# A change to a kernel

A Trainium2 kernel in raw Bass. Each change is traced through the code before it is run; then its result is given, and at the end why.

## The inputs

From the reference program:

~~~python
kernel_name = 'mk_rec_standalone_d1_rec_r8_9dac78'
~~~

The reference program's inputs, by name, type and shape:

~~~text
r_cont_feats: float32 [2048, 13]
r_cat_feats: int32 [2048, 26]
L0_rec_bias: float32 [1]
L0_rec_cat_t1: float32 [26, 12500]
L0_rec_cat_t2: float32 [26, 12500, 64]
L0_rec_cont_t1: float32 [13]
L0_rec_cont_t2: float32 [13, 64]
L0_rec_W1: float32 [2496, 1024]
L0_rec_b1: float32 [1024]
L0_rec_g1: float32 [1024]
L0_rec_be1: float32 [1024]
L0_rec_W2: float32 [1024, 512]
L0_rec_b2: float32 [512]
L0_rec_g2: float32 [512]
L0_rec_be2: float32 [512]
L0_rec_W3: float32 [512, 1]
L0_rec_b3: float32 [1]
~~~

## The kernel

This version passes the check below. Parts that the changes do not touch are left out, as marked.

~~~python
from contextlib import ExitStack
import concourse.bass as bass
from concourse import mybir
BATCH, CAT, CONT, VOCAB, DIM = 2048, 26, 13, 12500, 64
H1, H2 = 1024, 512
P = 128
EPS = 1e-5
TILES = BATCH // P
BT = 2
BLOCKS = TILES // BT
BC = BT * P
KT = CAT // 2
ROW = DIM + 1
PAIR = 2 * ROW
GROUPS = [(0, 4), (4, 8), (8, KT)]
C1 = H1 // P
C2 = H2 // P
ACC_BANKS = C1 * BC // 512
XT = 4
TP = 3
CONT_KT = -(-CONT // 2)
NB2 = 512
N2 = BATCH // NB2
EMPTY = 1
NORM_PARTS = [(0, 2), (2, C1)]
FM_STEPS = 8
PAR = 3 * C1 + 4 * C2 + 2
def build(nc, table, cat, cont_t, cont_tab, cont_diag, w1, w2, params, out):
    f32, f32r = mybir.dt.float32, mybir.dt.float32r
    i32, bf16 = mybir.dt.int32, mybir.dt.bfloat16
    ACT, ALU, AX = mybir.ActivationFunctionType, mybir.AluOpType, mybir.AxisListType
    ds = bass.ds
    base = -(-nc.sbuf_base // 32) * 32
    cursor = [base]
    def place(name, shape, dtype, size=4):
        n = size
        for d in shape[1:]:
            n *= d
        t = nc.alloc_sbuf_tensor_at(name, shape, dtype, offset=cursor[0])
        cursor[0] += -(-n // 32) * 32
        assert cursor[0] <= nc.sbuf_usable_end, (name, cursor[0])
        return t
    w1hi_at = cursor[0]
    w1hi = place("w1hi", [P, KT, H1], f32r)
    w1lo_at = cursor[0]
    w1lo = place("w1lo", [P, KT, H1], f32r)
    h1 = place("h1", [P, C1, BATCH], f32)
    emb = place("emb", [P, BT, KT * PAIR], f32)
    xhi = place("xhi", [P, XT, BC], f32r)
    xlo = place("xlo", [P, XT, BC], f32r)
    m_sb = place("m_sb", [CONT, H1], f32)
    cont_sb = place("cont_sb", [CONT, BC], f32)
    cont_sq = place("cont_sq", [CONT, BC], f32)
    ctab = place("ctab", [CONT, ROW], f32)
    ctab_sq = place("ctab_sq", [CONT, DIM], f32)
# ... lines 56 to 60 left out
    ident = place("ident", [P, P], f32)
    par = place("par", [P, PAR], f32)
# ... lines 63 to 75 left out
    stats1 = place("stats1", [P, C1, BLOCKS, 6], f32)
    mv1 = place("mv1", [P, C1, 2], f32)
    bn1 = place("bn1", [P, 5, C1], f32)
# ... lines 79 to 82 left out
    hhi = nc.alloc_sbuf_tensor_at("hhi", [P, C1, NB2], f32r, offset=w1hi_at + 4 * kt_bytes)
    hlo = nc.alloc_sbuf_tensor_at("hlo", [P, C1, NB2], f32r, offset=w1lo_at + 8 * kt_bytes)
    hfull = nc.alloc_sbuf_tensor_at("hfull", [P, 2, NB2], f32, offset=w1hi_at + 8 * kt_bytes)
# ... lines 86 to 89 left out
    fm = place("fm", [P, TILES], f32)
    stats2 = place("stats2", [P, C2, N2, 6], f32)
    mv2 = place("mv2", [P, C2, 2], f32)
    bn2 = place("bn2", [P, 5, C2], f32)
    zsum = place("zsum", [P, TILES], f32)
    prob = place("prob", [P, TILES, 2], f32)
    zpart = place("zpart", [P, TILES], f32)
    W2RAW_KT, W2LO_KT = 3, 7
    raw = h1[:, :, :].rearrange("p c (s n) -> p (c s) n", n=H1)
    RAW_SLOTS = C1 * BATCH // H1
    def raw_slot(k):
        return CONT_KT + k if k < RAW_SLOTS - CONT_KT else k - (RAW_SLOTS - CONT_KT)
    STD, RSTD, SCALE, MEAN_SCALE, SHIFT = range(5)
    b1, g1, be1 = (par[:, i * C1:(i + 1) * C1] for i in range(3))
    b2, g2, be2, w3 = (par[:, 3 * C1 + i * C2:3 * C1 + (i + 1) * C2] for i in range(4))
    bias_col, b3_col = par[:, PAR - 2:PAR - 1], par[:, PAR - 1:PAR]
    with ExitStack() as ctx:
        bank = [ctx.enter_context(nc.psum_tensor(f"bank{i}", [P, 512], f32)) for i in range(8)]
        acc = [bank[c * BC // 512][:, c * BC % 512:c * BC % 512 + BC] for c in range(C1)]
        tp = [bank[ACC_BANKS + i][:, 0:BC] for i in range(TP)]
        misc = bank[7][:, 0:BT * 128].rearrange("p (j c) -> p j c", j=BT)
        def sem(name):
            return ctx.enter_context(nc.semaphore(name))
        idx_in, par_in, diag_in, ctab_in = sem("idx_in"), sem("par_in"), sem("diag_in"), sem("ctab_in")
        wc_in = sem("wc_in")
        raw_in = [sem(f"raw_in{k}") for k in range(KT)]
        cont_in = sem("cont_in")
        off_made, ident_zero, ident_made = sem("off_made"), sem("ident_zero"), sem("ident_made")
        idx_step = sem("idx_step")
        idx_ready = [sem(f"idx_ready{g}") for g in range(len(GROUPS))]
        gathered = [sem(f"gathered{k}") for k in range(KT)]
        group_open = sem("group_open")
        m_done, m_ready = sem("m_done"), sem("m_ready")
        cnorm_ready, cont_sq_ready, cont_used = sem("cnorm_ready"), sem("cont_sq_ready"), sem("cont_used")
        w1hi_ready, w1_ready = sem("w1hi_ready"), sem("w1_ready")
        transposed, xhi_ready = sem("transposed"), sem("xhi_ready")
        split_done = [sem(f"split_done{s}") for s in range(TP)]
        x_used = [sem(f"x_used{s}") for s in range(XT)]
        acc_full = sem("acc_full")
# ... lines 129 to 133 left out
        stats1_done, mean1_ready = sem("stats1_done"), sem("mean1_ready")
        std1_ready, norm1_ready = sem("std1_ready"), sem("norm1_ready")
# ... lines 136 to 138 left out
        h_high, h_full, h_split = sem("h_high"), sem("h_full"), sem("h_split")
        h_used = [sem(f"h_used{k}") for k in range(C1 - 1)]
        acc2_full, acc2_free = sem("acc2_full"), sem("acc2_free")
        stats2_done, mean2_ready = sem("stats2_done"), sem("mean2_ready")
        std2_ready, norm2_ready = sem("std2_ready"), sem("norm2_ready")
        fin_step = sem("fin_step")
        out2_ready, u_ready = sem("out2_ready"), sem("u_ready")
        z_transposed, z_ready, prob_ready, neg_ready = (
            sem("z_transposed"), sem("z_ready"), sem("prob_ready"), sem("neg_ready"))
        out_done = sem("out_done")
        TP_USES = [len(range(s, KT, TP)) for s in range(TP)]
        X_USES = [len(range(s, KT - 1, XT)) for s in range(XT)]
        def bank2(n, m):
            return bank[(n + 1) % 2 * C2 + m][:, :]
        W2HI_AT = {8: (0, 1), 9: (2, 3), 10: (4, 5), 11: (6, 7)}
# ... lines 154 to 156 left out
        def _(sp):
# ... lines 158 to 163 left out
            for k in range(KT):
                if k == RAW_SLOTS - CONT_KT:
                    sp.wait_ge(m_done, 1)
                sp.dma_start(raw[:, raw_slot(k), :], w1[k * P:(k + 1) * P, :]).then_inc(raw_in[k], 16)
            with sp.Fori(0, BLOCKS) as b:
                sp.wait_ge(cont_used, b + EMPTY)
                sp.dma_start(cont_sb[:, :], cont_t[:, ds(b * BC, BC)]).then_inc(cont_in, 16)
            s = W2RAW_KT % XT
            sp.wait_ge(x_used[s], X_USES[s] * (BLOCKS - 1) + W2RAW_KT // XT + 1 + EMPTY)
            for k in range(C1):
                sp.dma_start(w2raw[:, k, :], w2[k * P:(k + 1) * P, :]).then_inc(w2_in, 16)
            sp.wait_ge(neg_ready, 1)
            sp.wait_ge(prob_ready, 1)
# ... lines 177 to 202 left out
        def _(act):
            act.dma_start(diag[:, :], cont_diag).then_inc(diag_in, 16)
            act.dma_start(ctab[:, :], cont_tab).then_inc(ctab_in, 16)
            act.dma_start(par[:, :], params).then_inc(par_in, 16)
            for free in (*squared, *acc_free):
                act.sem_inc(free, EMPTY)
            act.wait_ge(ctab_in, 16)
            nc.scalar.activation(ctab_sq[:, :], ctab[:, 0:DIM], ACT.Square,
                                 accum_out=cnorm[:, :]).then_inc(cnorm_ready, 1)
            for k in range(KT):
                act.wait_ge(raw_in[k], 16)
                nc.scalar.activation(w1hi[:, k, :], raw[:, raw_slot(k), :], ACT.Copy).then_inc(w1hi_ready, 1)
                if k == 3:
                    act.wait_ge(m_done, 1)
                    for half in range(2):
                        nc.scalar.activation(m_sb[:, half * 512:(half + 1) * 512], bank[half][0:CONT, :],
                                             ACT.Copy).then_inc(m_ready, 1)
            act.wait_ge(par_in, 16)
            def x_high(b, k):
                s = k % XT
                act.wait_ge(transposed, b * KT + (k + 1))
                if k == 0:
                    act.wait_ge(acc_full, ACC_BANKS * b + EMPTY)
                else:
                    act.wait_ge(x_used[s], X_USES[s] * b + (k // XT + EMPTY))
                nc.scalar.activation(xhi[:, s, :], tp[k % TP], ACT.Copy).then_inc(xhi_ready, 1)
            def square(b, g):
                k0, k1 = GROUPS[g]
                for j in range(BT):
                    rows = emb[:, j, :].rearrange("p (k c) -> p k c", c=PAIR)[:, k0:k1, 1:1 + P]
                    if j:
                        act.wait_ge(squared[g], BT * b + (j + EMPTY))
                    elif g:
                        act.wait_ge(squared[g - 1], BT * b + (BT + EMPTY))
                    else:
                        act.wait_ge(squared[-1], BT * b + EMPTY)
                    nc.scalar.activation(
                        junk[:, 0:(k1 - k0) * P].rearrange("p (k c) -> p k c", c=P), rows, ACT.Square,
                        accum_out=esq[:, ds(b * BT + j, 1), g]).then_inc(squared[g], 1)
            def sums_out(b, m):
                act.wait_ge(acc_full, b * ACC_BANKS + (m + 1 + EMPTY))
                for c in (2 * m, 2 * m + 1):
                    done = nc.scalar.activation(h1[:, c, ds(b * BC, BC)], acc[c], ACT.Identity,
                                                bias=b1[:, c:c + 1])
                done.then_inc(acc_free[m], 1)
            def cont_squares(b):
                act.wait_ge(cont_in, 16 * (b + 1))
                nc.scalar.activation(cont_sq[:, :], cont_sb[:, :], ACT.Square).then_inc(cont_sq_ready, 1)
            with act.Fori(0, BLOCKS - 1) as b:
                cont_squares(b)
                for g, (k0, k1) in enumerate(GROUPS):
# ... lines 254 to 271 left out
            def std(bn, mv, lo, hi, mean_ready, std_ready):
                act.wait_ge(mean_ready, hi)
                nc.scalar.activation(bn[:, STD, lo:hi], mv[:, lo:hi, 1], ACT.Sqrt,
                                     bias=eps[:, :]).then_inc(std_ready, 1)
            def hidden(n, k):
                i = n * C1 + k
                src = h1[:, k, n * NB2:(n + 1) * NB2]
                shift, scale = bn1[:, SHIFT, k:k + 1], bn1[:, SCALE, k:k + 1]
                if n >= 1:
                    if k < C1 - 1:
                        act.wait_ge(h_used[k], n)
                    else:
                        act.wait_ge(acc2_full, n * C2)
                nc.scalar.activation(hhi[:, k, :], src, ACT.Relu, bias=shift, scale=scale).then_inc(h_high, 1)
                if i >= 2:
                    act.wait_ge(h_split, i - 1)
                nc.scalar.activation(hfull[:, i % 2, :], src, ACT.Relu, bias=shift,
                                     scale=scale).then_inc(h_full, 1)
            def sums2_out(n, m):
                act.wait_ge(acc2_full, n * C2 + m + 1)
                nc.scalar.activation(h1[:, m, n * NB2:(n + 1) * NB2], bank2(n, m), ACT.Identity,
                                     bias=b2[:, m:m + 1]).then_inc(acc2_free, 1)
            early = NORM_PARTS[0][1]
            sums_out(b, 0)
            sums_out(b, 1)
            std(bn1, mv1, *NORM_PARTS[0], mean1_ready, std1_ready)
            act.wait_ge(norm1_ready, 1)
            for k in range(early):
                hidden(0, k)
            sums_out(b, 2)
            sums_out(b, 3)
            std(bn1, mv1, *NORM_PARTS[1], mean1_ready, std1_ready)
            act.wait_ge(norm1_ready, 2)
            for k in range(early, C1):
                hidden(0, k)
            square(b, len(GROUPS) - 1)
            for n in range(1, N2):
                for k in range(C1):
                    hidden(n, k)
                for m in range(C2):
                    sums2_out(n - 1, m)
            for m in range(C2):
                sums2_out(N2 - 1, m)
                std(bn2, mv2, m, m + 1, mean2_ready, std2_ready)
                act.wait_ge(norm2_ready, m + 1)
                for n in range(N2):
                    x = h1[:, m, n * NB2:(n + 1) * NB2]
                    nc.scalar.activation(x, x, ACT.Relu, bias=bn2[:, SHIFT, m:m + 1],
                                         scale=bn2[:, SCALE, m:m + 1]).then_inc(out2_ready, 1)
            nc.scalar.activation(warm[:, :], eps[:, :], ACT.Sigmoid)
            act.wait_ge(z_ready, 1)
            nc.scalar.activation(prob[:, :, 1], zsum[:, :], ACT.Sigmoid).then_inc(prob_ready, 1)
        @block.vector
        def _(dve):
            for free in (*summed, *split_done, misc_read, fm_step):
                dve.sem_inc(free, EMPTY)
            nc.vector.memset(eps[:, :], EPS).then_inc(eps_ready, 1)
            count = [0]
            def counted(ins):
                count[0] += 1
                ins.then_inc(idx_step, 1)
                dve.wait_ge(idx_step, count[0])
# ... lines 334 to 365 left out
            def group_sum(b, g):
                k0, k1 = GROUPS[g]
                rows = emb[:, :, :].rearrange("p j (k c) -> p j c k", c=PAIR)[:, :, :, k0:k1]
                nc.vector.tensor_reduce(part[:, g, :].rearrange("p (j c) -> p j c", c=PAIR), rows,
                                        AX.X, ALU.add).then_inc(summed[g], 1)
            def keep_misc(b):
                dve.wait_ge(misc_full, b + 1)
                nc.vector.tensor_copy(misc_sb[:, :, :], misc[:, :, 0:ROW + 1]).then_inc(misc_read, 1)
            def fm_terms(b):
                def done_steps(n):
                    dve.wait_ge(fm_step, FM_STEPS * b + (n + EMPTY))
# ... lines 377 to 400 left out
            def stats(b, m):
                dve.wait_ge(acc_free[m], b + (1 + EMPTY))
                for c in (2 * m, 2 * m + 1):
                    nc.vector.bn_stats(stats1[:, c, ds(b, 1), :].rearrange("p b s -> p (b s)"),
                                       h1[:, c, ds(b * BC, BC)]).then_inc(stats1_done, 1)
# ... lines 406 to 432 left out
            def chained(ins):
                steps[0] += 1
                ins.then_inc(norm_step, 1)
                dve.wait_ge(norm_step, steps[0])
            def norm(bn, mv, g, be, lo, hi, std_ready, part_no, norm_ready):
                dve.wait_ge(std_ready, part_no + 1)
                chained(nc.vector.reciprocal(bn[:, RSTD, lo:hi], bn[:, STD, lo:hi]))
                chained(nc.vector.tensor_tensor(bn[:, SCALE, lo:hi], g[:, lo:hi], bn[:, RSTD, lo:hi], ALU.mult))
                chained(nc.vector.tensor_tensor(bn[:, MEAN_SCALE, lo:hi], mv[:, lo:hi, 0],
                                                bn[:, SCALE, lo:hi], ALU.mult))
                nc.vector.tensor_tensor(bn[:, SHIFT, lo:hi], be[:, lo:hi], bn[:, MEAN_SCALE, lo:hi],
                                        ALU.subtract).then_inc(norm_ready, 1)
            def norm1(part_no):
                lo, hi = NORM_PARTS[part_no]
                dve.wait_ge(stats1_done, C1 * b + hi)
                for c in range(lo, hi):
                    nc.vector.bn_aggr(mv1[:, c, :],
                                      stats1[:, c, :, :].rearrange("p b s -> p (b s)")).then_inc(mean1_ready, 1)
                dve.wait_ge(mean1_ready, hi)
                norm(bn1, mv1, g1, be1, lo, hi, std1_ready, part_no, norm1_ready)
            def h_low(n, k):
                i = n * C1 + k
                dve.wait_ge(h_full, i + 1)
                nc.vector.tensor_tensor(hlo[:, k, :], hfull[:, i % 2, :], hhi[:, k, :].bitcast(f32),
                                        ALU.subtract).then_inc(h_split, 1)
            def statistics2(n, m):
                dve.wait_ge(acc2_free, n * C2 + m + 1)
                nc.vector.bn_stats(stats2[:, m, n, :],
                                   h1[:, m, n * NB2:(n + 1) * NB2]).then_inc(stats2_done, 1)
            early = NORM_PARTS[0][1]
            stats(b, 0)
            norm1(0)
            stats(b, 1)
            for k in range(early):
                h_low(0, k)
            stats(b, 2)
            stats(b, 3)
            norm1(1)
            for k in range(early, C1):
                h_low(0, k)
            group_sum(b, len(GROUPS) - 1)
            fm_terms(b)
            dve.wait_ge(fm_step, FM_STEPS * BLOCKS + EMPTY)
            for g in range(len(GROUPS)):
                dve.wait_ge(squared[g], BT * BLOCKS + EMPTY)
# ... lines 478 to 484 left out
                    h_low(n, k)
                for m in range(C2):
                    statistics2(n - 1, m)
            def z_sum(n):
                dve.wait_ge(z_transposed, n + 1)
                t0, t1 = n * NB2 // P, (n + 1) * NB2 // P
                chained(nc.vector.tensor_reduce(zpart[:, t0:t1],
                                                bank[C2 + n][:, :].rearrange("p (t c) -> p t c", c=P),
                                                AX.X, ALU.add))
            for m in range(C2):
                statistics2(N2 - 1, m)
                dve.wait_ge(stats2_done, (N2 - 1) * C2 + m + 1)
                nc.vector.bn_aggr(mv2[:, m, :],
                                  stats2[:, m, :, :].rearrange("p n s -> p (n s)")).then_inc(mean2_ready, 1)
                dve.wait_ge(mean2_ready, m + 1)
                norm(bn2, mv2, g2, be2, m, m + 1, std2_ready, m, norm2_ready)
                for n in range(N2):
                    cols = slice(n * NB2, (n + 1) * NB2)
                    u, x, w = h1[:, 0, cols], h1[:, m, cols], w3[:, m:m + 1]
                    dve.wait_ge(out2_ready, m * N2 + n + 1)
                    if m == 0:
                        nc.vector.tensor_scalar(u, x, w, None, ALU.mult).then_inc(u_ready, 1)
                    else:
                        dve.wait_ge(u_ready, (m - 1) * N2 + n + 1)
                        nc.vector.scalar_tensor_tensor(out=u, in0=x, scalar=w, in1=u, op0=ALU.mult,
                                                       op1=ALU.add).then_inc(u_ready, 1)
                    if m == C2 - 1 and n >= 1:
                        z_sum(n - 1)
            z_sum(N2 - 1)
            nc.vector.tensor_tensor(zsum[:, :], zpart[:, :], fm[:, :], ALU.add).then_inc(z_ready, 1)
            dve.wait_ge(prob_ready, 1)
            nc.vector.tensor_scalar(prob[:, :, 0], prob[:, :, 1], -1.0, 1.0, ALU.mult, ALU.add).then_inc(neg_ready, 1)
        @block.tensor
        def _(pe):
# ... lines 519 to 529 left out
            pe.wait_ge(ident_made, 1)
            pe.wait_ge(ctab_in, 16)
            pe.wait_ge(cnorm_ready, 1)
            pe.wait_ge(m_ready, 2)
            with pe.Fori(0, BLOCKS) as b:
                def transpose(k):
                    s = k % TP
                    pe.wait_ge(gathered[k], 16 * 2 * BT * (b + 1))
                    pe.wait_ge(split_done[s], TP_USES[s] * b + (k // TP + EMPTY))
                    for j in range(BT):
                        done = nc.tensor.transpose(tp[s][:, j * P:(j + 1) * P],
                                                   emb[:, j, k * PAIR + 1:k * PAIR + 1 + P], ident[:, :])
                    done.then_inc(transposed, 1)
                def multiply(k):
                    s = k % XT
                    pe.wait_ge(split_done[k % TP], TP_USES[k % TP] * b + (k // TP + 1 + EMPTY))
                    pe.wait_ge(w1_ready, k + 1)
                    last = k == KT - 1
                    for c in range(C1):
                        cols = slice(c * P, (c + 1) * P)
                        for n, (w, x) in enumerate(((w1hi, xhi), (w1hi, xlo), (w1lo, xhi))):
                            done = nc.tensor.matmul(acc[c], w[:, k, cols], x[:, s, :], start=False,
                                                    stop=(last and n == 2), skip_group_check=True)
                        if last and c % 2:
                            done.then_inc(acc_full, 1)
                    if not last:
                        done.then_inc(x_used[s], 1)
                transpose(0)
                pe.wait_ge(cont_in, 16 * (b + 1))
                pe.wait_ge(misc_read, b + EMPTY)
                pe.wait_ge(cont_sq_ready, b + 1)
                for j in range(BT):
                    cols = slice(j * P, (j + 1) * P)
                    nc.tensor.matmul(misc[:, j, 0:ROW], cont_sb[:, cols], ctab[:, :], start=True, stop=True)
                    done = nc.tensor.matmul(misc[:, j, ROW:ROW + 1], cont_sq[:, cols], cnorm[:, :],
                                            start=True, stop=True)
                done.then_inc(misc_full, 1)
                for c in range(C1):
                    if c % 2 == 0:
                        pe.wait_ge(acc_free[c // 2], b + EMPTY)
                    done = nc.tensor.matmul(acc[c], m_sb[:, c * P:(c + 1) * P], cont_sb[:, :],
                                            start=(c % 2 == 0), stop=False, skip_group_check=True)
                done.then_inc(cont_used, 1)
                for k in range(1, KT):
                    transpose(k)
                    multiply(k - 1)
                multiply(KT - 1)
            terms = ((w2hi, hhi), (w2lo, hhi), (w2hi, hlo))
            def products(n, k, m, which):
                cols = slice(m * P, (m + 1) * P)
                for i in which:
                    w, x = terms[i]
                    done = nc.tensor.matmul(bank2(n, m), w[:, k, cols], x[:, k, :],
                                            start=(k == 0 and i == 0), stop=(k == C1 - 1 and i == 2))
                if k == C1 - 1 and i == 2:
                    done.then_inc(acc2_full, 1)
                return done
# ... lines 587 to 604 left out
            for m in range(C2):
                for k in range(C1):
                    if m == 0:
                        pe.wait_ge(h_split, n * C1 + k + 1)
                    products(n, k, m, (0, 1, 2))
            for n in range(N2):
                pe.wait_ge(u_ready, (C2 - 1) * N2 + n + 1)
                for t in range(NB2 // P):
                    done = nc.tensor.transpose(bank[C2 + n][:, t * P:(t + 1) * P],
                                               h1[:, 0, n * NB2 + t * P:n * NB2 + (t + 1) * P], ident[:, :])
                done.then_inc(z_transposed, 1)
def kernel(**inputs):
    import numpy as np
    import concourse.bacc as bacc
    from concourse.bass_utils import run_bass_kernel_spmd
    x = {k.replace("L0_rec_", ""): np.asarray(v) for k, v in inputs.items()}
    table = np.empty((CAT, VOCAB, ROW), np.float32)
    table[0::2, :, 0], table[0::2, :, 1:] = x["cat_t1"][0::2], x["cat_t2"][0::2]
    table[1::2, :, DIM], table[1::2, :, :DIM] = x["cat_t1"][1::2], x["cat_t2"][1::2]
    cat = np.ascontiguousarray(x["r_cat_feats"].reshape(P, TILES * CAT))
    cont_t = np.ascontiguousarray(x["r_cont_feats"].reshape(P, TILES, CONT).transpose(2, 1, 0).reshape(CONT, BATCH))
    cont_tab = np.concatenate([x["cont_t2"], x["cont_t1"][:, None]], axis=1)
    cont_diag = np.zeros((P, CONT_KT, CONT), np.float32)
    for f in range(CONT):
        cont_diag[(f % 2) * DIM:(f % 2 + 1) * DIM, f // 2, f] = x["cont_t2"][f]
    cols = [x[n].reshape(-1, P).T for n in ("b1", "g1", "be1", "b2", "g2", "be2", "W3")]
    cols += [np.broadcast_to(x[n].reshape(1, 1), (P, 1)) for n in ("bias", "b3")]
    arrays = {
        "table": table.reshape(CAT * VOCAB, ROW), "cat": cat, "cont_t": cont_t, "cont_tab": cont_tab,
        "cont_diag": cont_diag.reshape(P, CONT_KT * CONT), "w1": x["W1"], "w2": x["W2"],
        "params": np.concatenate(cols, axis=1),
    }
    arrays = {f"in_{k}": np.ascontiguousarray(v) for k, v in arrays.items()}
    nc = bacc.Bacc("TRN2", target_bir_lowering=False, num_devices=1)
    args = [nc.dram_tensor(k, v.shape, mybir.dt.from_np(v.dtype), kind="ExternalInput").ap()
            for k, v in arrays.items()]
    out = nc.dram_tensor("out", (BATCH, 2), mybir.dt.float32, kind="ExternalOutput").ap()
    build(nc, *args, out.rearrange("(p t) c -> p (t c)", p=P))
    r = run_bass_kernel_spmd(nc, [arrays], core_ids=[0])
    return r.results[0]["out"]
~~~

## The check

Each version is built for the chip and then run in the instruction-level simulator with its race detector on. The run must end, and the outputs must be finite and agree with the reference within bounds. A version can fail by a data race, a semaphore race, a deadlock, NaN or inf, wrong values, a read of memory that it has not written, or a refusal by the build. The simulator fills memory that was never written with NaN and refuses most reads of bytes that still belong to an earlier tile. The race detector takes semaphore waits and drains, with what follows from them, as order. Queue order serves between TensorE's matmuls and transposes, except in the row-tile case below; on another engine it does not order a compute instruction's write after an earlier compute instruction's read, whatever the distance. It also counts as data races, when nothing orders them, two engines on one PSUM bank and 32-partition quadrant, reads included; two matmuls from different row tiles of one tiling mode into one bank and quadrant; and two Pool instructions in which different Q7 cores both read or both write the same 16 partitions, the cores being counted from each operand's start partition. A wait on an engine's compute instruction covers its earlier compute instructions. Most reads of SBUF or PSUM bytes last written under another tensor's name are refused, padding included.

## Change 1, to the kernel above

~~~diff
--- before.py
+++ after.py
@@ -22,10 +22,11 @@
 NB2 = 512
 N2 = BATCH // NB2
 EMPTY = 1
-NORM_PARTS = [(0, 2), (2, C1)]
+NORM_PARTS = [(0, 1), (1, 2), (2, 4), (4, 6), (6, 8)]
 FM_STEPS = 8
-PAR = 3 * C1 + 4 * C2 + 2
-def build(nc, table, cat, cont_t, cont_tab, cont_diag, w1, w2, params, out):
+PAR = 2 * C1 + 4 * C2 + 2
+CROWS = CONT + 1
+def build(nc, table, cat, cont_t, cont_tab, cont_diag, w1, w2, b1_row, params, out):
     f32, f32r = mybir.dt.float32, mybir.dt.float32r
     i32, bf16 = mybir.dt.int32, mybir.dt.bfloat16
     ACT, ALU, AX = mybir.ActivationFunctionType, mybir.AluOpType, mybir.AxisListType
@@ -48,8 +49,8 @@
     emb = place("emb", [P, BT, KT * PAIR], f32)
     xhi = place("xhi", [P, XT, BC], f32r)
     xlo = place("xlo", [P, XT, BC], f32r)
-    m_sb = place("m_sb", [CONT, H1], f32)
-    cont_sb = place("cont_sb", [CONT, BC], f32)
+    m_sb = place("m_sb", [CROWS, H1], f32)
+    cont_sb = place("cont_sb", [CROWS, BC], f32)
     cont_sq = place("cont_sq", [CONT, BC], f32)
     ctab = place("ctab", [CONT, ROW], f32)
     ctab_sq = place("ctab_sq", [CONT, DIM], f32)
@@ -93,25 +94,27 @@
     bn2 = place("bn2", [P, 5, C2], f32)
     zsum = place("zsum", [P, TILES], f32)
     prob = place("prob", [P, TILES, 2], f32)
-    zpart = place("zpart", [P, TILES], f32)
+    ones = place("ones", [P, 1], f32)
+    out_shift = place("out_shift", [P, 1], f32)
     W2RAW_KT, W2LO_KT = 3, 7
     raw = h1[:, :, :].rearrange("p c (s n) -> p (c s) n", n=H1)
     RAW_SLOTS = C1 * BATCH // H1
     def raw_slot(k):
         return CONT_KT + k if k < RAW_SLOTS - CONT_KT else k - (RAW_SLOTS - CONT_KT)
     STD, RSTD, SCALE, MEAN_SCALE, SHIFT = range(5)
-    b1, g1, be1 = (par[:, i * C1:(i + 1) * C1] for i in range(3))
-    b2, g2, be2, w3 = (par[:, 3 * C1 + i * C2:3 * C1 + (i + 1) * C2] for i in range(4))
+    g1, be1 = (par[:, i * C1:(i + 1) * C1] for i in range(2))
+    b2, g2, be2, w3 = (par[:, 2 * C1 + i * C2:2 * C1 + (i + 1) * C2] for i in range(4))
     bias_col, b3_col = par[:, PAR - 2:PAR - 1], par[:, PAR - 1:PAR]
     with ExitStack() as ctx:
         bank = [ctx.enter_context(nc.psum_tensor(f"bank{i}", [P, 512], f32)) for i in range(8)]
         acc = [bank[c * BC // 512][:, c * BC % 512:c * BC % 512 + BC] for c in range(C1)]
         tp = [bank[ACC_BANKS + i][:, 0:BC] for i in range(TP)]
+        z = bank[4][:, 0:TILES]
         misc = bank[7][:, 0:BT * 128].rearrange("p (j c) -> p j c", j=BT)
         def sem(name):
             return ctx.enter_context(nc.semaphore(name))
         idx_in, par_in, diag_in, ctab_in = sem("idx_in"), sem("par_in"), sem("diag_in"), sem("ctab_in")
-        wc_in = sem("wc_in")
+        wc_in, b1_in, cont_ones = sem("wc_in"), sem("b1_in"), sem("cont_ones")
         raw_in = [sem(f"raw_in{k}") for k in range(KT)]
         cont_in = sem("cont_in")
         off_made, ident_zero, ident_made = sem("off_made"), sem("ident_zero"), sem("ident_made")
@@ -143,8 +146,9 @@
         std2_ready, norm2_ready = sem("std2_ready"), sem("norm2_ready")
         fin_step = sem("fin_step")
         out2_ready, u_ready = sem("out2_ready"), sem("u_ready")
-        z_transposed, z_ready, prob_ready, neg_ready = (
-            sem("z_transposed"), sem("z_ready"), sem("prob_ready"), sem("neg_ready"))
+        ones_ready, shift_ready, own_step = sem("ones_ready"), sem("shift_ready"), sem("own_step")
+        z_done, z_ready, prob_ready, neg_ready = (
+            sem("z_done"), sem("z_ready"), sem("prob_ready"), sem("neg_ready"))
         out_done = sem("out_done")
         TP_USES = [len(range(s, KT, TP)) for s in range(TP)]
         X_USES = [len(range(s, KT - 1, XT)) for s in range(XT)]
@@ -165,9 +169,10 @@
                 if k == RAW_SLOTS - CONT_KT:
                     sp.wait_ge(m_done, 1)
                 sp.dma_start(raw[:, raw_slot(k), :], w1[k * P:(k + 1) * P, :]).then_inc(raw_in[k], 16)
+            sp.wait_ge(cont_ones, 1)
             with sp.Fori(0, BLOCKS) as b:
                 sp.wait_ge(cont_used, b + EMPTY)
-                sp.dma_start(cont_sb[:, :], cont_t[:, ds(b * BC, BC)]).then_inc(cont_in, 16)
+                sp.dma_start(cont_sb[0:CONT, :], cont_t[:, ds(b * BC, BC)]).then_inc(cont_in, 16)
             s = W2RAW_KT % XT
             sp.wait_ge(x_used[s], X_USES[s] * (BLOCKS - 1) + W2RAW_KT // XT + 1 + EMPTY)
             for k in range(C1):
@@ -204,6 +209,7 @@
             act.dma_start(diag[:, :], cont_diag).then_inc(diag_in, 16)
             act.dma_start(ctab[:, :], cont_tab).then_inc(ctab_in, 16)
             act.dma_start(par[:, :], params).then_inc(par_in, 16)
+            act.dma_start(m_sb[CONT:CROWS, :], b1_row).then_inc(b1_in, 16)
             for free in (*squared, *acc_free):
                 act.sem_inc(free, EMPTY)
             act.wait_ge(ctab_in, 16)
@@ -215,7 +221,7 @@
                 if k == 3:
                     act.wait_ge(m_done, 1)
                     for half in range(2):
-                        nc.scalar.activation(m_sb[:, half * 512:(half + 1) * 512], bank[half][0:CONT, :],
+                        nc.scalar.activation(m_sb[0:CONT, half * 512:(half + 1) * 512], bank[half][0:CONT, :],
                                              ACT.Copy).then_inc(m_ready, 1)
             act.wait_ge(par_in, 16)
             def x_high(b, k):
@@ -242,12 +248,14 @@
             def sums_out(b, m):
                 act.wait_ge(acc_full, b * ACC_BANKS + (m + 1 + EMPTY))
                 for c in (2 * m, 2 * m + 1):
-                    done = nc.scalar.activation(h1[:, c, ds(b * BC, BC)], acc[c], ACT.Identity,
-                                                bias=b1[:, c:c + 1])
+                    done = nc.scalar.activation(h1[:, c, ds(b * BC, BC)], acc[c], ACT.Copy)
                 done.then_inc(acc_free[m], 1)
+            def last_sums_out(m):
+                act.wait_ge(stats1_done, C1 * (BLOCKS - 1) + 2 * m + 2)
+                sums_out(BLOCKS - 1, m)
             def cont_squares(b):
                 act.wait_ge(cont_in, 16 * (b + 1))
-                nc.scalar.activation(cont_sq[:, :], cont_sb[:, :], ACT.Square).then_inc(cont_sq_ready, 1)
+                nc.scalar.activation(cont_sq[:, :], cont_sb[0:CONT, :], ACT.Square).then_inc(cont_sq_ready, 1)
             with act.Fori(0, BLOCKS - 1) as b:
                 cont_squares(b)
                 for g, (k0, k1) in enumerate(GROUPS):
@@ -273,51 +281,82 @@
                 act.wait_ge(mean_ready, hi)
                 nc.scalar.activation(bn[:, STD, lo:hi], mv[:, lo:hi, 1], ACT.Sqrt,
                                      bias=eps[:, :]).then_inc(std_ready, 1)
-            def hidden(n, k):
-                i = n * C1 + k
+            def std1(part_no):
+                std(bn1, mv1, *NORM_PARTS[part_no], mean1_ready, std1_ready)
+            def hidden_high(n, k):
                 src = h1[:, k, n * NB2:(n + 1) * NB2]
-                shift, scale = bn1[:, SHIFT, k:k + 1], bn1[:, SCALE, k:k + 1]
                 if n >= 1:
                     if k < C1 - 1:
                         act.wait_ge(h_used[k], n)
                     else:
                         act.wait_ge(acc2_full, n * C2)
-                nc.scalar.activation(hhi[:, k, :], src, ACT.Relu, bias=shift, scale=scale).then_inc(h_high, 1)
+                nc.scalar.activation(hhi[:, k, :], src, ACT.Relu, bias=bn1[:, SHIFT, k:k + 1],
+                                     scale=bn1[:, SCALE, k:k + 1]).then_inc(h_high, 1)
+            def hidden_full(n, k):
+                i = n * C1 + k
                 if i >= 2:
                     act.wait_ge(h_split, i - 1)
-                nc.scalar.activation(hfull[:, i % 2, :], src, ACT.Relu, bias=shift,
-                                     scale=scale).then_inc(h_full, 1)
+                nc.scalar.activation(hfull[:, i % 2, :], h1[:, k, n * NB2:(n + 1) * NB2], ACT.Relu,
+                                     bias=bn1[:, SHIFT, k:k + 1],
+                                     scale=bn1[:, SCALE, k:k + 1]).then_inc(h_full, 1)
             def sums2_out(n, m):
-                act.wait_ge(acc2_full, n * C2 + m + 1)
+                act.wait_ge(stats2_done, n * C2 + m + 1)
                 nc.scalar.activation(h1[:, m, n * NB2:(n + 1) * NB2], bank2(n, m), ACT.Identity,
                                      bias=b2[:, m:m + 1]).then_inc(acc2_free, 1)
-            early = NORM_PARTS[0][1]
-            sums_out(b, 0)
-            sums_out(b, 1)
-            std(bn1, mv1, *NORM_PARTS[0], mean1_ready, std1_ready)
+            std1(0)
             act.wait_ge(norm1_ready, 1)
-            for k in range(early):
-                hidden(0, k)
-            sums_out(b, 2)
-            sums_out(b, 3)
-            std(bn1, mv1, *NORM_PARTS[1], mean1_ready, std1_ready)
+            hidden_high(0, 0)
+            std1(1)
+            hidden_full(0, 0)
             act.wait_ge(norm1_ready, 2)
-            for k in range(early, C1):
-                hidden(0, k)
+            hidden_high(0, 1)
+            hidden_full(0, 1)
+            std1(2)
+            last_sums_out(0)
+            act.wait_ge(norm1_ready, 3)
+            hidden_high(0, 2)
+            hidden_full(0, 2)
+            last_sums_out(1)
+            std1(3)
+            hidden_high(0, 3)
+            hidden_full(0, 3)
+            act.wait_ge(norm1_ready, 4)
+            hidden_high(0, 4)
+            hidden_full(0, 4)
+            std1(4)
+            last_sums_out(2)
+            hidden_high(0, 5)
+            hidden_full(0, 5)
+            last_sums_out(3)
+            act.wait_ge(norm1_ready, 5)
+            for k in range(6, C1):
+                hidden_high(0, k)
+                hidden_full(0, k)
             square(b, len(GROUPS) - 1)
             for n in range(1, N2):
                 for k in range(C1):
-                    hidden(n, k)
+                    hidden_high(n, k)
+                    hidden_full(n, k)
                 for m in range(C2):
                     sums2_out(n - 1, m)
-            for m in range(C2):
+            def out2(m, n):
+                x = h1[:, m, n * NB2:(n + 1) * NB2]
+                nc.scalar.activation(x, x, ACT.Relu, bias=bn2[:, SHIFT, m:m + 1],
+                                     scale=bn2[:, SCALE, m:m + 1]).then_inc(out2_ready, 1)
+            for m in range(C2 - 1):
+                std(bn2, mv2, m, m + 1, mean2_ready, std2_ready)
                 sums2_out(N2 - 1, m)
-                std(bn2, mv2, m, m + 1, mean2_ready, std2_ready)
                 act.wait_ge(norm2_ready, m + 1)
                 for n in range(N2):
-                    x = h1[:, m, n * NB2:(n + 1) * NB2]
-                    nc.scalar.activation(x, x, ACT.Relu, bias=bn2[:, SHIFT, m:m + 1],
-                                         scale=bn2[:, SCALE, m:m + 1]).then_inc(out2_ready, 1)
+                    out2(m, n)
+            m = C2 - 1
+            std(bn2, mv2, m, m + 1, mean2_ready, std2_ready)
+            act.wait_ge(norm2_ready, m + 1)
+            for n in range(1, N2 - 1):
+                out2(m, n)
+            act.wait_ge(shift_ready, 1)
+            nc.scalar.activation(h1[:, m, (N2 - 1) * NB2:], bank2(N2 - 1, m), ACT.Relu, bias=out_shift[:, :],
+                                 scale=bn2[:, SCALE, m:m + 1]).then_inc(out2_ready, 1)
             nc.scalar.activation(warm[:, :], eps[:, :], ACT.Sigmoid)
             act.wait_ge(z_ready, 1)
             nc.scalar.activation(prob[:, :, 1], zsum[:, :], ACT.Sigmoid).then_inc(prob_ready, 1)
@@ -326,6 +365,7 @@
             for free in (*summed, *split_done, misc_read, fm_step):
                 dve.sem_inc(free, EMPTY)
             nc.vector.memset(eps[:, :], EPS).then_inc(eps_ready, 1)
+            nc.vector.memset(cont_sb[:, :], 1.0).then_inc(cont_ones, 1)
             count = [0]
             def counted(ins):
                 count[0] += 1
@@ -434,42 +474,66 @@
                 steps[0] += 1
                 ins.then_inc(norm_step, 1)
                 dve.wait_ge(norm_step, steps[0])
-            def norm(bn, mv, g, be, lo, hi, std_ready, part_no, norm_ready):
+            def norm(bn, mv, bias, g, be, lo, hi, std_ready, part_no, norm_ready):
                 dve.wait_ge(std_ready, part_no + 1)
                 chained(nc.vector.reciprocal(bn[:, RSTD, lo:hi], bn[:, STD, lo:hi]))
                 chained(nc.vector.tensor_tensor(bn[:, SCALE, lo:hi], g[:, lo:hi], bn[:, RSTD, lo:hi], ALU.mult))
-                chained(nc.vector.tensor_tensor(bn[:, MEAN_SCALE, lo:hi], mv[:, lo:hi, 0],
-                                                bn[:, SCALE, lo:hi], ALU.mult))
+                if bias is None:
+                    chained(nc.vector.tensor_tensor(bn[:, MEAN_SCALE, lo:hi], mv[:, lo:hi, 0],
+                                                    bn[:, SCALE, lo:hi], ALU.mult))
+                else:
+                    chained(nc.vector.scalar_tensor_tensor(
+                        out=bn[:, MEAN_SCALE, lo:hi], in0=mv[:, lo:hi, 0], scalar=bias[:, lo:hi],
+                        in1=bn[:, SCALE, lo:hi], op0=ALU.add, op1=ALU.mult))
                 nc.vector.tensor_tensor(bn[:, SHIFT, lo:hi], be[:, lo:hi], bn[:, MEAN_SCALE, lo:hi],
                                         ALU.subtract).then_inc(norm_ready, 1)
+            def last_stats(c):
+                dve.wait_ge(acc_full, b * ACC_BANKS + (c // 2 + 1 + EMPTY))
+                nc.vector.bn_stats(stats1[:, c, b, :], acc[c]).then_inc(stats1_done, 1)
+            def mean1(c):
+                dve.wait_ge(stats1_done, C1 * b + c + 1)
+                nc.vector.bn_aggr(mv1[:, c, :],
+                                  stats1[:, c, :, :].rearrange("p b s -> p (b s)")).then_inc(mean1_ready, 1)
             def norm1(part_no):
                 lo, hi = NORM_PARTS[part_no]
-                dve.wait_ge(stats1_done, C1 * b + hi)
-                for c in range(lo, hi):
-                    nc.vector.bn_aggr(mv1[:, c, :],
-                                      stats1[:, c, :, :].rearrange("p b s -> p (b s)")).then_inc(mean1_ready, 1)
                 dve.wait_ge(mean1_ready, hi)
-                norm(bn1, mv1, g1, be1, lo, hi, std1_ready, part_no, norm1_ready)
+                norm(bn1, mv1, None, g1, be1, lo, hi, std1_ready, part_no, norm1_ready)
             def h_low(n, k):
                 i = n * C1 + k
                 dve.wait_ge(h_full, i + 1)
                 nc.vector.tensor_tensor(hlo[:, k, :], hfull[:, i % 2, :], hhi[:, k, :].bitcast(f32),
                                         ALU.subtract).then_inc(h_split, 1)
             def statistics2(n, m):
-                dve.wait_ge(acc2_free, n * C2 + m + 1)
-                nc.vector.bn_stats(stats2[:, m, n, :],
-                                   h1[:, m, n * NB2:(n + 1) * NB2]).then_inc(stats2_done, 1)
-            early = NORM_PARTS[0][1]
-            stats(b, 0)
+                dve.wait_ge(acc2_full, n * C2 + m + 1)
+                nc.vector.bn_stats(stats2[:, m, n, :], bank2(n, m)).then_inc(stats2_done, 1)
+            last_stats(0)
+            mean1(0)
+            last_stats(1)
             norm1(0)
-            stats(b, 1)
-            for k in range(early):
+            mean1(1)
+            last_stats(2)
+            last_stats(3)
+            norm1(1)
+            mean1(2)
+            mean1(3)
+            h_low(0, 0)
+            h_low(0, 1)
+            norm1(2)
+            last_stats(4)
+            last_stats(5)
+            mean1(4)
+            mean1(5)
+            h_low(0, 2)
+            last_stats(6)
+            last_stats(7)
+            mean1(6)
+            mean1(7)
+            norm1(3)
+            h_low(0, 3)
+            norm1(4)
+            for k in range(4, C1):
                 h_low(0, k)
-            stats(b, 2)
-            stats(b, 3)
-            norm1(1)
-            for k in range(early, C1):
-                h_low(0, k)
+            nc.vector.memset(ones[:, :], 1.0).then_inc(ones_ready, 1)
             group_sum(b, len(GROUPS) - 1)
             fm_terms(b)
             dve.wait_ge(fm_step, FM_STEPS * BLOCKS + EMPTY)
@@ -485,33 +549,41 @@
                     h_low(n, k)
                 for m in range(C2):
                     statistics2(n - 1, m)
-            def z_sum(n):
-                dve.wait_ge(z_transposed, n + 1)
-                t0, t1 = n * NB2 // P, (n + 1) * NB2 // P
-                chained(nc.vector.tensor_reduce(zpart[:, t0:t1],
-                                                bank[C2 + n][:, :].rearrange("p (t c) -> p t c", c=P),
-                                                AX.X, ALU.add))
-            for m in range(C2):
-                statistics2(N2 - 1, m)
+            def weighted(m, n):
+                cols = slice(n * NB2, (n + 1) * NB2)
+                u, x, w = h1[:, 0, cols], h1[:, m, cols], w3[:, m:m + 1]
+                if m == 0:
+                    nc.vector.tensor_scalar(u, x, w, None, ALU.mult).then_inc(u_ready, 1)
+                else:
+                    dve.wait_ge(u_ready, (m - 1) * N2 + n + 1)
+                    nc.vector.scalar_tensor_tensor(out=u, in0=x, scalar=w, in1=u, op0=ALU.mult,
+                                                   op1=ALU.add).then_inc(u_ready, 1)
+            def mean2(m):
                 dve.wait_ge(stats2_done, (N2 - 1) * C2 + m + 1)
                 nc.vector.bn_aggr(mv2[:, m, :],
                                   stats2[:, m, :, :].rearrange("p n s -> p (n s)")).then_inc(mean2_ready, 1)
                 dve.wait_ge(mean2_ready, m + 1)
-                norm(bn2, mv2, g2, be2, m, m + 1, std2_ready, m, norm2_ready)
-                for n in range(N2):
-                    cols = slice(n * NB2, (n + 1) * NB2)
-                    u, x, w = h1[:, 0, cols], h1[:, m, cols], w3[:, m:m + 1]
-                    dve.wait_ge(out2_ready, m * N2 + n + 1)
-                    if m == 0:
-                        nc.vector.tensor_scalar(u, x, w, None, ALU.mult).then_inc(u_ready, 1)
-                    else:
-                        dve.wait_ge(u_ready, (m - 1) * N2 + n + 1)
-                        nc.vector.scalar_tensor_tensor(out=u, in0=x, scalar=w, in1=u, op0=ALU.mult,
-                                                       op1=ALU.add).then_inc(u_ready, 1)
-                    if m == C2 - 1 and n >= 1:
-                        z_sum(n - 1)
-            z_sum(N2 - 1)
-            nc.vector.tensor_tensor(zsum[:, :], zpart[:, :], fm[:, :], ALU.add).then_inc(z_ready, 1)
+            for m in range(C2):
+                statistics2(N2 - 1, m)
+                mean2(m)
+                norm(bn2, mv2, b2, g2, be2, m, m + 1, std2_ready, m, norm2_ready)
+                if m < C2 - 1:
+                    for n in range(N2):
+                        dve.wait_ge(out2_ready, m * N2 + n + 1)
+                        weighted(m, n)
+            dve.wait_ge(norm2_ready, C2)
+            scale, shift = bn2[:, SCALE, m:m + 1], bn2[:, SHIFT, m:m + 1]
+            nc.vector.scalar_tensor_tensor(out=out_shift[:, :], in0=scale, scalar=b2[:, m:m + 1], in1=shift,
+                                           op0=ALU.mult, op1=ALU.add).then_inc(shift_ready, 1)
+            own = h1[:, m, 0:NB2]
+            nc.vector.tensor_scalar(own, own, scale, shift, ALU.mult, ALU.add).then_inc(own_step, 1)
+            dve.wait_ge(own_step, 1)
+            nc.vector.tensor_scalar(own, own, 0.0, w3[:, m:m + 1], ALU.max, ALU.mult).then_inc(own_step, 1)
+            for n in range(1, N2):
+                dve.wait_ge(out2_ready, m * N2 + n)
+                weighted(m, n)
+            dve.wait_ge(z_done, 1)
+            nc.vector.tensor_tensor(zsum[:, :], z, fm[:, :], ALU.add).then_inc(z_ready, 1)
             dve.wait_ge(prob_ready, 1)
             nc.vector.tensor_scalar(prob[:, :, 0], prob[:, :, 1], -1.0, 1.0, ALU.mult, ALU.add).then_inc(neg_ready, 1)
         @block.tensor
@@ -531,36 +603,51 @@
             pe.wait_ge(ctab_in, 16)
             pe.wait_ge(cnorm_ready, 1)
             pe.wait_ge(m_ready, 2)
-            with pe.Fori(0, BLOCKS) as b:
-                def transpose(k):
-                    s = k % TP
-                    pe.wait_ge(gathered[k], 16 * 2 * BT * (b + 1))
-                    pe.wait_ge(split_done[s], TP_USES[s] * b + (k // TP + EMPTY))
-                    for j in range(BT):
-                        done = nc.tensor.transpose(tp[s][:, j * P:(j + 1) * P],
-                                                   emb[:, j, k * PAIR + 1:k * PAIR + 1 + P], ident[:, :])
-                    done.then_inc(transposed, 1)
-                def multiply(k):
-                    s = k % XT
-                    pe.wait_ge(split_done[k % TP], TP_USES[k % TP] * b + (k // TP + 1 + EMPTY))
-                    pe.wait_ge(w1_ready, k + 1)
-                    last = k == KT - 1
-                    for c in range(C1):
-                        cols = slice(c * P, (c + 1) * P)
-                        for n, (w, x) in enumerate(((w1hi, xhi), (w1hi, xlo), (w1lo, xhi))):
-                            done = nc.tensor.matmul(acc[c], w[:, k, cols], x[:, s, :], start=False,
-                                                    stop=(last and n == 2), skip_group_check=True)
-                        if last and c % 2:
-                            done.then_inc(acc_full, 1)
-                    if not last:
-                        done.then_inc(x_used[s], 1)
-                transpose(0)
+            pe.wait_ge(b1_in, 16)
+            def transpose(b, k):
+                s = k % TP
+                pe.wait_ge(gathered[k], 16 * 2 * BT * (b + 1))
+                pe.wait_ge(split_done[s], TP_USES[s] * b + (k // TP + EMPTY))
+                for j in range(BT):
+                    done = nc.tensor.transpose(tp[s][:, j * P:(j + 1) * P],
+                                               emb[:, j, k * PAIR + 1:k * PAIR + 1 + P], ident[:, :])
+                done.then_inc(transposed, 1)
+            def product(k, c, w, x, stop=False):
+                return nc.tensor.matmul(acc[c], w[:, k, c * P:(c + 1) * P], x[:, k % XT, :], start=False,
+                                        stop=stop, skip_group_check=True)
+            def multiply(b, k):
+                pe.wait_ge(split_done[k % TP], TP_USES[k % TP] * b + (k // TP + 1 + EMPTY))
+                pe.wait_ge(w1_ready, k + 1)
+                last = k == KT - 1
+                for c in range(C1):
+                    product(k, c, w1hi, xhi)
+                    product(k, c, w1hi, xlo)
+                    done = product(k, c, w1lo, xhi, stop=last)
+                    if last and c % 2:
+                        done.then_inc(acc_full, 1)
+                if not last:
+                    done.then_inc(x_used[k % XT], 1)
+            def multiply_last(b):
+                k = KT - 1
+                pe.wait_ge(xhi_ready, KT * (b + 1))
+                pe.wait_ge(w1_ready, k + 1)
+                for m in range(ACC_BANKS):
+                    pair = (2 * m, 2 * m + 1)
+                    for c in pair:
+                        product(k, c, w1hi, xhi)
+                        product(k, c, w1lo, xhi)
+                    if m == 0:
+                        pe.wait_ge(split_done[k % TP], TP_USES[k % TP] * b + (k // TP + 1 + EMPTY))
+                    for c in pair:
+                        done = product(k, c, w1hi, xlo, stop=True)
+                    done.then_inc(acc_full, 1)
+            def continuous(b):
                 pe.wait_ge(cont_in, 16 * (b + 1))
                 pe.wait_ge(misc_read, b + EMPTY)
                 pe.wait_ge(cont_sq_ready, b + 1)
                 for j in range(BT):
                     cols = slice(j * P, (j + 1) * P)
-                    nc.tensor.matmul(misc[:, j, 0:ROW], cont_sb[:, cols], ctab[:, :], start=True, stop=True)
+                    nc.tensor.matmul(misc[:, j, 0:ROW], cont_sb[0:CONT, cols], ctab[:, :], start=True, stop=True)
                     done = nc.tensor.matmul(misc[:, j, ROW:ROW + 1], cont_sq[:, cols], cnorm[:, :],
                                             start=True, stop=True)
                 done.then_inc(misc_full, 1)
@@ -570,10 +657,20 @@
                     done = nc.tensor.matmul(acc[c], m_sb[:, c * P:(c + 1) * P], cont_sb[:, :],
                                             start=(c % 2 == 0), stop=False, skip_group_check=True)
                 done.then_inc(cont_used, 1)
+            with pe.Fori(0, BLOCKS - 1) as b:
+                transpose(b, 0)
+                continuous(b)
                 for k in range(1, KT):
-                    transpose(k)
-                    multiply(k - 1)
-                multiply(KT - 1)
+                    transpose(b, k)
+                    multiply(b, k - 1)
+                multiply(b, KT - 1)
+            b = BLOCKS - 1
+            transpose(b, 0)
+            continuous(b)
+            for k in range(1, KT):
+                multiply(b, k - 1)
+                transpose(b, k)
+            multiply_last(b)
             terms = ((w2hi, hhi), (w2lo, hhi), (w2hi, hlo))
             def products(n, k, m, which):
                 cols = slice(m * P, (m + 1) * P)
@@ -607,12 +704,23 @@
                     if m == 0:
                         pe.wait_ge(h_split, n * C1 + k + 1)
                     products(n, k, m, (0, 1, 2))
-            for n in range(N2):
-                pe.wait_ge(u_ready, (C2 - 1) * N2 + n + 1)
-                for t in range(NB2 // P):
-                    done = nc.tensor.transpose(bank[C2 + n][:, t * P:(t + 1) * P],
-                                               h1[:, 0, n * NB2 + t * P:n * NB2 + (t + 1) * P], ident[:, :])
-                done.then_inc(z_transposed, 1)
+            def z_part(x, t, w, start, stop):
+                return nc.tensor.matmul(z[:, t:t + 1], x[:, t * P:(t + 1) * P], w, start=start, stop=stop,
+                                        skip_group_check=True)
+            own = range(NB2 // P)
+            pe.wait_ge(acc2_free, (N2 - 1) * C2)
+            pe.wait_ge(ones_ready, 1)
+            pe.wait_ge(u_ready, (C2 - 2) * N2 + 1)
+            for t in own:
+                z_part(h1[:, 0, :], t, ones[:, :], t == 0, False)
+            pe.wait_ge(own_step, 2)
+            for t in own:
+                z_part(h1[:, C2 - 1, :], t, ones[:, :], False, True)
+            for n in range(1, N2):
+                pe.wait_ge(u_ready, (C2 - 1) * N2 + n)
+                for t in range(n * NB2 // P, (n + 1) * NB2 // P):
+                    done = z_part(h1[:, 0, :], t, ones[:, :], False, True)
+            done.then_inc(z_done, 1)
 def kernel(**inputs):
     import numpy as np
     import concourse.bacc as bacc
@@ -627,11 +735,12 @@
     cont_diag = np.zeros((P, CONT_KT, CONT), np.float32)
     for f in range(CONT):
         cont_diag[(f % 2) * DIM:(f % 2 + 1) * DIM, f // 2, f] = x["cont_t2"][f]
-    cols = [x[n].reshape(-1, P).T for n in ("b1", "g1", "be1", "b2", "g2", "be2", "W3")]
+    cols = [x[n].reshape(-1, P).T for n in ("g1", "be1", "b2", "g2", "be2", "W3")]
     cols += [np.broadcast_to(x[n].reshape(1, 1), (P, 1)) for n in ("bias", "b3")]
     arrays = {
         "table": table.reshape(CAT * VOCAB, ROW), "cat": cat, "cont_t": cont_t, "cont_tab": cont_tab,
         "cont_diag": cont_diag.reshape(P, CONT_KT * CONT), "w1": x["W1"], "w2": x["W2"],
+        "b1_row": x["b1"].reshape(1, H1),
         "params": np.concatenate(cols, axis=1),
     }
     arrays = {f"in_{k}": np.ascontiguousarray(v) for k, v in arrays.items()}
~~~

### Trace

1. Hunks in order.
- NORM_PARTS has five parts. PAR is 34. CROWS is 14. `b1_row` is a new argument.
- `m_sb` and `cont_sb` gain partition 13.
- `zpart` goes. `ones`, `out_shift` and `z` (bank 4, columns 0..15) come. Semaphores `b1_in`, `cont_ones`, `ones_ready`, `shift_ready`, `own_step` and `z_done` are new.
- SP waits `cont_ones` and loads 13 rows. ACT loads the b1 row.
- ACT: `sums_out` uses Copy. The tail is reordered with `std1`, `hidden_high`, `hidden_full` and `last_sums_out`. `sums2_out` waits `stats2_done`. `std` for bn2 moves before `sums2_out(N2 - 1, m)`. The last chunk is read from PSUM.
- DVE: a memset of `cont_sb`, statistics from PSUM, a bias in `norm`, and the `own` path.
- PE: functions take b, the last block is peeled, `multiply_last` is new, and z comes from matmuls with `ones`.
- Host: columns and arrays.

2. Are the new bytes written before use? DVE memsets all 14 rows of `cont_sb` from partition 0. SP waits `cont_ones` 1 before its first load of rows 0..12, and PE waits `cont_in`, so row 13 is ordered for PE too. `m_sb[13]` comes by DMA and PE waits `b1_in` 16. Rows 0..12 come from ACT under `m_ready` 2. The ACT and DMA rows are disjoint.

3. Host layout: g1 8, be1 8, b2, g2, be2 and W3 4 each, plus 2, make 34 = PAR. The dict order (w2, b1_row, params) matches `build`. For output c, `m_sb[13, c*P+p]` is b1[c*P+p], the value the old bias column held. SBUF does not grow: `par` shrinks, and two 32-byte tiles replace `zpart`'s 64 bytes.

4. Do ACT and DVE share banks in the last block? `last_stats(c)` waits `acc_full` at 4b+c//2+2, then reads acc[c]. `last_sums_out(m)` waits `stats1_done` 56+2m+2, so both DVE reads of bank m are over before ACT reads it. PE signals after the pair's last matmul and goes to the next bank. No overlap.

5. Can the new tail deadlock?
- `std1(0)` needs `mean1_ready` 1, from `mean1(0)`, which needs only `stats1_done` 57. DVE `norm1(0)` then gets `std1_ready` 1.
- `std1(1)` needs `mean1(1)`, which follows `norm1(0)`. `norm1(1)` needs `std1_ready` 2, already issued.
- `std1(2)` needs 4 means, issued before `h_low(0, 0)`. `h_low(0,0)` and `h_low(0,1)` need `h_full` 1 and 2, both ahead of ACT's wait for `norm1_ready` 3.
- `std1(3)` needs 6 means, before `h_low(0, 2)`. `hidden_full(0,4)` needs `h_split` 3, from `h_low(0,2)`. `norm1(3)` precedes `h_low(0,3)` and needs `std1_ready` 4, present.
- `std1(4)` needs 8 means, present. `hidden_full(0,5)` needs `h_split` 4, from `h_low(0,3)`, which precedes `norm1(4)`.
The chain drains.

6. Does `hhi` overwrite live weights? It sits at w1hi kt 4..7 and `hfull` starts at kt 8. `hidden_high(0,0)` follows `norm1_ready` 1, hence `acc_full` for bank 0 in the last block; by then PE has finished k=0..11, and only kt 12 is still read. Closed by `dve.wait_ge(acc_full, ...)` in `last_stats`.

7. Peeled PE block: `multiply(b, k-1)` waits for the split of k-1, whose transpose was issued a step earlier. `multiply_last` waits `xhi_ready` 104 before xhi and `split_done` before xlo. The stopping matmul of each pair carries `acc_full`. x_low is not printed, but its `split_done` counts are unchanged.

8. z in bank 4. bank2(2,0) is bank 4, bank2(3,m) is bank m. PE waits `acc2_free` 12, which ACT reaches only after `stats2_done` 12, so DVE and ACT are both out of bank 4. The t=0 matmul with start clears the bank's bits, so by the Trainium skill's PSUM page columns 1..15 overwrite first and columns 0..3 then add. `u_ready` 9 is m=2, n=0; `own_step` 2 is the other part; n=1..3 wait 13, 14, 15, the counts DVE posts. The final add has one PSUM input, after `z_done`.

9. Algebra of layer 2: h1 holds y+b2 and mv2 the mean of y, so SHIFT = be-(mean+b2)*scale is right. The last chunk reads y from bank 3 with scale*b2+shift. `out2_ready` reaches 12 after m=0..2, then 13, 14, 15 for n=1..3, matching `m * N2 + n`.

10. Is DVE's `own` ordered after ACT wrote h1[:,3,0:512]? DVE waits `std2_ready` 4, posted by ACT after `sums2_out(0,3)`. Covered.

11. What does moving `std` do on ACT? The old order was `sums2_out(N2 - 1, m)`, then `std`, then `act.wait_ge(norm2_ready, m + 1)`. DVE's `norm` waits `std2_ready`, so the norm wait covered the earlier `sums2_out`. The new order for m=0..2 is `std(...)`, `sums2_out(N2 - 1, m)`, `act.wait_ge(norm2_ready, m + 1)`, then `out2(m, 0..3)`.
- For m=0: std incs `std2_ready` to 1; `sums2_out(3,0)` writes h1[:,0,1536:2048] and incs `acc2_free` to 13; `norm2_ready` 1 depends on `std2_ready` 1, posted before that write. `out2(0,3)` then reads and rewrites h1[:,0,1536:2048].

12. Does another wait close it? `statistics2` now waits `acc2_full`, no longer `acc2_free`, so DVE learns nothing of `sums2_out(3,m)` before posting `norm2_ready`. PE's only printed late wait on `acc2_free` is 12, below 13, and PE does not feed `norm2_ready`. ACT has no wait between `sums2_out(3,0)` and `out2(0,3)` except `norm2_ready` 1. `out2(0,0..2)` lie between, but are queue order only.

13. Does ACT queue order suffice at three instructions' distance? The check takes semaphore waits and drains as order, and names only TensorE for queue order. The Trainium skill's VectorE page says a same-engine read after write is not made safe by the pipeline flush, though it measured one intervening op as a cure there, and the compiler treats it as needing a semaphore. In this code `square` waits for the previous `squared` before rewriting `junk`, even across blocks, and `weighted` waits `u_ready` at a distance, so same-engine accesses elsewhere carry waits. The pair is write then read, and write then write, on the same 512 columns.

14. For m=1 and m=2 the same pair recurs. For m=3 it does not: the last chunk bypasses h1 and n=1..2 were written before `std(3)`.

15. Weighing: banks, counts, values and progress close. What remains is ACT's `sums2_out(3, m)` against `out2(m, 3)` on h1[:, m, 1536:2048], first met at m=0, with its old ordering through `std2_ready` removed. The forecast is a data race; the remaining doubt is whether queue distance on ACT is accepted for a read after a write.

Verdict before the run: it fails with a data race (chance of passing: 30 in 100).

### Result

The version failed with a data race.

~~~text
RaceCondition: Single-core race (core 0)
READ(h1_51) without proper synchronization with prior op WRITE(h1_51) which is Activation instruction #336, but this READ is only synchronized with Activation instructions through #335.
Prior Instruction I-842 : ACT Activation wait:S[stats2_done]>=13 out=[dt.float32@h1_51_set+1536:[[16384, 128], [1, 512]]] in=[dt.float32@bank0_set:[[512, 128], [1, 512]], dt.float32@par_66_set+16:[[34, 128], [1, 1]], 1, 0] func=ActivationFunctionType.Identity  update:S[acc2_free]++1
Current Instruction I-847 : ACT Activation out=[dt.float32@h1_51_set+1536:[[16384, 128], [1, 512]]] in=[dt.float32@h1_51_set+1536:[[16384, 128], [1, 512]], dt.float32@bn2_95_set+16:[[20, 128], [1, 1]], dt.float32@bn2_95_set+8:[[20, 128], [1, 1]], 0] func=ActivationFunctionType.Relu  update:S[out2_ready]++1
~~~

## Trying a fix

Step 11 found this fault. I-842 is `sums2_out(3, 0)`, waiting `stats2_done` 13, and I-847 is `out2(0, 3)`. Both touch `h1` from column 1536. Instruction #335 is `std`, which now precedes write #336, so `norm2_ready` stops short of it. m=1 and m=2 repeat it.

~~~diff
--- before.py
+++ after.py
@@ -341,4 +341,6 @@
                     sums2_out(n - 1, m)
             def out2(m, n):
+                if n == N2 - 1:
+                    act.wait_ge(acc2_free, (N2 - 1) * C2 + m + 1)
                 x = h1[:, m, n * NB2:(n + 1) * NB2]
                 nc.scalar.activation(x, x, ACT.Relu, bias=bn2[:, SHIFT, m:m + 1],
~~~

`acc2_free` stands at 12 after n=0..2, and `sums2_out(3, m)` raises it to 13, 14 and 15, exactly the counts awaited. The last chunk of m=3 never enters `out2`, so no wait asks for 16. Each uncounted increment follows the ACT wait, and PE's wait for 12 is served by ordered ACT increments. No deadlock or space cost follows. The doubt is a second fault in the large change that this race hid. Chance of passing: 86 in 100.

The patched version passed the check.

The run confirms that the wait on `acc2_free` orders the last chunk for m=0..2, and no second fault showed; the patched version was not run on a chip. The patch cures the fault. It keeps `std` ahead of `sums2_out`, and gives up only the freedom of `out2(m, 3)` to start before that write completes. Putting `sums2_out(N2 - 1, m)` back ahead of `std` would also restore the order, but would undo that part of the change.

## Why change 1 failed

The check takes semaphore waits and drains as order, and queue order between TensorE's matmuls and transposes, except for two matmuls from different row tiles of one tiling mode into one bank and quadrant. Before the change `std` followed the write, so DVE's wait on `std_ready` carried it into `norm2_ready`. DVE's `statistics2(N2 - 1, m)` also waited for `acc2_free`, which the write itself raises. The change removed both paths.

Chip harm is unclear. The Trainium skill reports stale same-engine reads, mostly on VectorE, which one intervening VectorE operation removed; here three ACT instructions lie between.

The trace in hindsight. One clause of step 12 is false: PE does feed `norm2_ready`, since `statistics2(N2 - 1, m)` waits PE's `acc2_full`. Its conclusion stands, because `sums2_out(N2 - 1, m)` waits `stats2_done` and so runs only after that `acc2_full` count, which cannot cover it. Steps 11 and 12 decided the case. The result settles step 13's doubt: three ACT instructions between the write and the read do not count as order in this check. Step 14's recurrence at m=1 and m=2 is not in the report, which stops at the first pair; the patched version waits for 14 and 15 there, but no run tested those waits alone. Step 12 rested partly on left-out PE lines, and step 7 on the left-out x_low.

To carry over. When an instruction is moved behind the one whose semaphore used to cover it through another engine's wait, recheck which later same-engine accesses relied on that count; in this run, queue order on ACT did not serve for such a read.
